# A change to a kernel

A Trainium2 kernel in raw Bass. Each change is traced through the code before it is run; then its result is given, and at the end why.

## The inputs

The reference program's inputs, by name, type and shape:

~~~text
x: float32 [32, 64, 128]
ctx_1024: float32 [32, 64, 128]
mask_Bx1x1xS2_bk0: bool [32, 1, 1, 64]
L0_xattn_Wq: float32 [128, 128]
L0_xattn_Wk: float32 [128, 128]
L0_xattn_Wv: float32 [128, 128]
L0_xattn_Wo: float32 [128, 128]
L0_ffn_router_w: float32 [16, 128]
L0_ffn_router_bias: float32 [16]
L0_ffn_up_proj: float32 [16, 128, 64]
L0_ffn_gate_proj: float32 [16, 128, 64]
L0_ffn_down_proj: float32 [16, 64, 128]
L0_ffn_sh_gate: float32 [128, 128]
L0_ffn_sh_up: float32 [128, 128]
L0_ffn_sh_down: float32 [128, 128]
~~~

## The kernel

This version passes the check below. Parts that the changes do not touch are left out, as marked.

~~~python
from contextlib import ExitStack
import numpy as np
import concourse.bass as bass
from concourse import mybir
F32 = mybir.dt.float32
F32R = mybir.dt.float32r
U8 = mybir.dt.uint8
U32 = mybir.dt.uint32
ALU = mybir.AluOpType
ACT = mybir.ActivationFunctionType
AX_X = mybir.AxisListType.X
P = 128
BATCHES, S, D = 32, 64, 128
HEADS, DK = 16, 8
TOKENS = BATCHES * S
TILES = TOKENS // P
BPT = P // S
HG = HEADS // 2
HQ = HG // 2
QROWS = HQ * DK
ROWS = BPT * QROWS
PAIRS = HEADS // 2
DV = DK + 1
PW = 32
EXPERTS, E_DIM = 16, 64
EPAIRS = EXPERTS // 2
UNITS = EPAIRS + 1
GT = 4
GROUPS = TILES // GT
GN = GT * P
SPREADS = 4
LN_EPS = 1e-5
# ... lines 33 to 38 stand in the diff
    with stack:
        def sb(name, shape, dt=F32):
            return stack.enter_context(nc.sbuf_tensor(name, shape, dt))
        def sem(name):
            return stack.enter_context(nc.semaphore(name))
        consts_sb = sb("consts_sb", [P, P + HQ + 2 * BPT + EXPERTS])
        ident_sb = consts_sb[:, 0:P]
# ... lines 46 to 52 left out
        w_moe_sb = sb("w_moe_sb", [P, W_MOE])
        w_hi = sb("w_hi", [P, W_MOE], F32R)
        w_lo = sb("w_lo", [P, W_MOE], F32R)
        x_sb = sb("x_sb", [P, TILES, D])
        q_all = sb("q_all", [P, TILES, 2, S])
        k_all = sb("k_all", [P, TILES, 2, S])
        v_all = sb("v_all", [P, TILES, BPT, PAIRS, 2, DV])
# ... lines 60 to 66 stand in the diff
        share_key = sb("share_key", [P, BATCHES])
        valid_key = sb("valid_key", [P, BATCHES])
        ones_sb = sb("ones_sb", [P, P])
# ... lines 70 to 83 left out
        neg_half = sb("neg_half", [P, GT])
        eps_sb = sb("eps_sb", [P, GT])
        pause = sb("pause", [P, 8])
        q_blk = [sb(f"q_blk{p}", [P, 2, BPT, S]) for p in range(2)]
        k_blk = [sb(f"k_blk{p}", [P, 2, HQ, S]) for p in range(2)]
        pvt_sb = sb("pvt_sb", [P, 2 * P])
        smax = [sb(f"smax{p}", [P, HEADS]) for p in range(2)]
        prob = [sb(f"prob{p}", [P, HEADS * S]) for p in range(2)]
        prob_t = [sb(f"prob_t{p}", [P, PAIRS, P]) for p in range(2)]
        inv_den = [sb(f"inv_den{p}", [P, HEADS]) for p in range(2)]
        att = [sb(f"att{p}", [P, HEADS, DK]) for p in range(2)]
        att_t = [sb(f"att_t{p}", [P, P]) for p in range(2)]
        stats2 = [sb(f"stats2_{p}", [P, 6]) for p in range(2)]
        mv2 = [sb(f"mv2_{p}", [P, 2]) for p in range(2)]
        veps2 = [sb(f"veps2_{p}", [P, 1]) for p in range(2)]
        bias2 = [sb(f"bias2_{p}", [P, 1]) for p in range(2)]
        rstd2 = [sb(f"rstd2_{p}", [P, 1]) for p in range(2)]
        xn2 = [sb(f"xn2_{p}", [P, D]) for p in range(2)]
        xt2 = [sb(f"xt2_{p}", [P, P]) for p in range(2)]
        top_v = sb("top_v", [P, TILES, 8])
        top_i = sb("top_i", [P, TILES, 8], U32)
        top_f = sb("top_f", [P, TILES, 2])
        gap = sb("gap", [P, TILES])
        half_tanh = sb("half_tanh", [P, TILES])
        w_top = sb("w_top", [P, TILES, 2])
        comb = sb("comb", [P, TILES, EXPERTS])
        comb_b = sb("comb_b", [P, TILES, EXPERTS])
        sig = [sb(f"sig{p}", [P, GN]) for p in range(2)]
        hid_u = [sb(f"hid_u{p}", [P, GN]) for p in range(2)]
        hid = [sb(f"hid{k}", [P, GN]) for k in range(2)] + [cmix_sb[1]]
        hid_hi = [sb(f"hid_hi{k}", [P, GN], F32R) for k in range(3)]
# ... lines 115 to 121 stand in the diff
        s_mask_col = sem("s_mask_col")
        s_mask_row = sem("s_mask_row")
        s_wproj = sem("s_wproj")
        s_wmoe = sem("s_wmoe")
# ... lines 126 to 152 left out
        s_q_sb = sem("s_q_sb")
        s_k = sem("s_k")
        s_k_sb = sem("s_k_sb")
        s_blk = sem("s_blk")
        s_score = [sem(f"s_score{g}") for g in range(2)]
        s_max = [sem(f"s_max{g}") for g in range(2)]
        s_sub = [sem(f"s_sub{g}") for g in range(2)]
        s_exp = [sem(f"s_exp{g}") for g in range(2)]
        s_pt = [sem(f"s_pt{h}") for h in range(2)]
        s_pt_sb = [sem(f"s_pt_sb{h}") for h in range(2)]
        s_pvt = sem("s_pvt")
        s_pvt_sb = sem("s_pvt_sb")
        s_pv = sem("s_pv")
        s_iden = sem("s_iden")
        s_att = sem("s_att")
        s_at = sem("s_at")
        s_at_sb = sem("s_at_sb")
        s_wo = sem("s_wo")
        s_x1 = sem("s_x1")
        s_stat2 = sem("s_stat2")
        s_mv2 = sem("s_mv2")
        s_veps2 = sem("s_veps2")
        s_rstd2 = sem("s_rstd2")
        s_bias2 = sem("s_bias2")
        s_xn2 = sem("s_xn2")
        s_xt2 = sem("s_xt2")
        s_xt2_hi = sem("s_xt2_hi")
        s_xt2_lo = sem("s_xt2_lo")
        s_w_hi = sem("s_w_hi")
        s_w_lo = sem("s_w_lo")
        s_logit = sem("s_logit")
# ... lines 184 to 193 stand in the diff
        s_spread = [sem(f"s_spread{k}") for k in range(SPREADS)]
        s_gate = sem("s_gate")
# ... lines 196 to 211 left out
        score_ps = [banks[5], banks[6], banks[3]]
        def score_bank(tile, g):
            return score_ps[(2 * tile + g) % 3]
        pt_ps = [banks[7], banks[0]]
        pvt_ps = banks[1][:, 0:2 * P]
        pv_ps = banks[1][:, 2 * P:]
# ... lines 218 to 229 stand in the diff
        def pipeline(eng, step):
            for t in range(LEAD + 1, TILES):
                step(t, t % 2, lambda lag: 0 <= t - lag < TILES)
        def expert_slots(eng, slot, first):
            for m in range(first, UNITS):
                slot(0, m)
            with eng.Fori(0, GROUPS - 1) as i:
                for m in range(UNITS):
                    slot(i + 1, m)
            for m in range(2):
                slot(GROUPS, m)
# ... lines 241 to 248 left out
        def hid_pieces(g, m):
            last_unit = isinstance(g, int) and (g, m) == (GROUPS, 0)
            return [slice(h * GN // 2, (h + 1) * GN // 2) for h in range(2)] if last_unit else [slice(0, GN)]
        def wait_hid(eng, g, m):
            if m == 0:
                eng.wait_ge(s_hid_u, g * UNITS + 1)
            elif m > 0:
# ... lines 256 to 273 stand in the diff
        block = stack.enter_context(nc.Block())
        @block.sync
        def _(sp):
            sp.dma_start(x_sb[:, 0:GT, :], x_view[:, 0:GT, :]).then_inc(s_x[0], 16)
            sp.dma_start(consts_sb[:, :], consts).then_inc(s_const, 16)
            for p in range(2):
                sp.dma_start(ctxt_sb[p][:, :], ctx_t[:, p * GN:(p + 1) * GN]).then_inc(s_ctxt[p], 16)
                sp.dma_start(ctx_sb[p][:, :, :], ctx_view[:, p * GT:(p + 1) * GT, :]).then_inc(s_ctx[p], 16)
                sp.dma_start(x_sb[:, (p + 1) * GT:(p + 2) * GT, :], x_view[:, (p + 1) * GT:(p + 2) * GT, :]).then_inc(s_x[p + 1], 16)
            sp.dma_start(x_sb[:, 3 * GT:, :], x_view[:, 3 * GT:, :]).then_inc(s_x[3], 16)
            for p in range(2):
                g = p + 2
                sp.wait_ge(s_ctxv, g - 1)
                sp.dma_start(ctx_sb[p][:, :, :], ctx_view[:, g * GT:(g + 1) * GT, :]).then_inc(s_ctx[p], 16)
# ... lines 288 to 302 stand in the diff
            def store_result(n):
                sp.wait_ge(s_y, n + 1)
                tiles = slice(n * GT, (n + 1) * GT) if n < GROUPS - 1 else last_half(n - (GROUPS - 1))
                sp.dma_start(out_view[:, tiles, :], x_sb[:, tiles, :]).then_inc(s_out, 16)
# ... lines 307 to 315 stand in the diff
            for n in range(GROUPS - 1, GROUPS + 1):
                store_result(n)
            sp.wait_ge(s_out, 16 * (GROUPS + 1))
        @block.gpsimd
        def _(pool):
            nc.gpsimd.memset(ones_sb[:, :], 1.0).then_inc(s_half, 1)
            nc.gpsimd.memset(neg_half[:, :], -0.5).then_inc(s_half, 1)
            nc.gpsimd.memset(eps_sb[:, :], LN_EPS).then_inc(s_half, 1)
# ... lines 324 to 370 left out
            pool.wait_ge(s_q_sb, GROUPS)
            pool.wait_ge(s_k_sb, GROUPS)
            LOW_WEIGHTS = ((0, 1, 2), (3, 4), (5, 6), (7, 8))
            def low_weights(u):
                cols = slice(u * W_UNIT, (u + 1) * W_UNIT)
# ... lines 376 to 409 stand in the diff
            act.dma_start(mrow8[:, :], mask_row.broadcast_to([P, TOKENS])).then_inc(s_mask_row, 16)
            act.dma_start(w_att_sb[:, :], w_att).then_inc(s_wproj, 16)
            def mask_row_of(g):
                nc.scalar.copy(mix_all[:, g * GT:(g + 1) * GT, :].rearrange("p t k -> p (t k)"),
                               mrow8[:, g * GN:(g + 1) * GN]).then_inc(s_mrow, 1)
# ... lines 415 to 425 left out
            def project(g, p):
# ... lines 427 to 434 left out
                else:
                    peel(step, LEAD)
                act.wait_ge(s_q, g + 1)
                nc.scalar.copy(q_all[:, g * GT:(g + 1) * GT, :, :].rearrange("p t g s -> p g t s"),
                               q_ps[:, :].rearrange("p (g t s) -> p g t s", g=2, t=GT)).then_inc(s_q_sb, 1)
                act.wait_ge(s_k, g + 1)
# ... lines 441 to 489 stand in the diff
            def silu(g, m):
                n, r = g * UNITS + m, m % 2
# ... lines 492 to 495 left out
            def high_part(g, m):
                n, k = g * UNITS + m, (m - 1) % 3
                wait_hid(act, g, m - 1)
                if exists(g, m, back=4):
# ... lines 500 to 508 stand in the diff
                    nc.scalar.copy(moe_t[:, :], moe_ps[:, :]).then_inc(s_moe_sb, 1)
                if exists(g, m):
                    silu(g, m)
# ... lines 512 to 531 stand in the diff
                nc.scalar.copy(moe_t[:, cols], moe_ps[:, cols]).then_inc(s_moe_sb, 1)
        @block.vector
        def _(dve):
            def norm1(g, p):
                dve.wait_ge(s_x[g], 16)
                for i in range(GT):
                    nc.vector.bn_stats(stats1[p][:, i, :], x_sb[:, g * GT + i, :]).then_inc(s_stat1, 1)
# ... lines 539 to 565 left out
            nc.vector.tensor_tensor(
                inv_half[:, :].rearrange("p (t b) -> p t b", b=BPT), inv_valid[:, :].rearrange("p (t b) -> p t b", b=BPT),
                half_mask_sb.rearrange("p (o b) -> p o b", o=1).broadcast_to([P, TILES, BPT]), ALU.mult).then_inc(s_ihalf, 1)
# ... lines 569 to 572 left out
            for e in range(2):
                rows = slice(e * S, (e + 1) * S)
# ... lines 575 to 647 stand in the diff
                    peel(step, LEAD)
                if g + 1 < GROUPS:
                    norm1(g + 1, 1 - p)
                dve.wait_ge(s_v, g + 1)
                for b in range(BPT):
                    rows = slice(b * S, (b + 1) * S)
                    share = share_key[rows, g * GT * BPT:(g + 1) * GT * BPT].rearrange("p (t b) -> p t b", b=BPT)
                    for e in range(2):
                        last = nc.vector.tensor_tensor(
# ... lines 657 to 688 left out
            def slot(g, m):
                if exists(g, m):
                    product(g, m)
                if exists(g, m, back=1):
                    low_part(g, m)
                if exists(g, m) and m > 0:
                    weighted(g, m)
# ... lines 696 to 716 stand in the diff
                nc.vector.tensor_tensor(rows, yt_half[h][:, 0:GN // 2].rearrange("p (t d) -> p t d", d=D), rows,
                                        ALU.add).then_inc(s_y, 1)
        @block.tensor
        def _(pe):
# ... lines 721 to 768 left out
            def values_as_rows(t):
                pe.wait_ge(s_pvt_sb, t + 1)
                for g in range(2):
                    last = nc.tensor.transpose(pv_ps[:, g * P:(g + 1) * P], pvt_sb[:, g * P:(g + 1) * P], ident_sb)
                last.then_inc(s_pv, 1)
            def attention_transposed(t, p):
                pe.wait_ge(s_att, t + 1)
                if t > 0:
                    pe.wait_ge(s_x1, t)
                nc.tensor.transpose(at_ps, att[p][:, :, :].rearrange("p h d -> p (h d)"), ident_sb).then_inc(s_at, 1)
            def output_projection(t, p):
                pe.wait_ge(s_at_sb, t + 1)
# ... lines 781 to 803 stand in the diff
                        for b in range(BPT):
                            last = nc.tensor.matmul(
# ... lines 806 to 861 stand in the diff
                project(g, g % 2, first=g == 0)
            def three_products(out, w_parts, moving_parts, start, stop):
                (wh, wl), (mh, ml) = w_parts, moving_parts
                for k, (w, moving) in enumerate(((wh, mh), (wh, ml), (wl, mh))):
                    last = nc.tensor.matmul(out, w, moving, start=start and k == 0, stop=stop and k == 2)
                return last
            def sums_as_rows():
# ... lines 869 to 879 stand in the diff
                if m == 0:
                    pe.wait_ge(s_xt2_lo, g * GT + GT)
                if isinstance(g, int):
                    pe.wait_ge(s_w_lo, m + 1)
                if exists(g, m, back=2):
                    pe.wait_ge(s_sig, n - back_to_buffer(m) + 1)
                three_products(gate_ps[r][:, :], (w_slice(w_hi, m, 0), w_slice(w_lo, m, 0)), x_parts(g),
                               True, True).then_inc(s_gate, 1)
            def up(g, m):
                n, r = g * UNITS + m, m % 2
                if exists(g, m, back=2):
                    pe.wait_ge(s_hid_u, n - back_to_buffer(m) + 1)
                three_products(up_ps[r][:, :], (w_slice(w_hi, m, 1), w_slice(w_lo, m, 1)), x_parts(g),
                               True, True).then_inc(s_up, 1)
            def x_parts(g):
                return xt2_hi[:, bass.ds(g * GN, GN)], xt2_lo[:, bass.ds(g * GN, GN)]
            def slot(g, m):
                if exists(g, m):
                    gate(g, m)
# ... lines 899 to 905 stand in the diff
                    u = (m - 2) % UNITS
                    if u == 0 and exists(g, m, back=UNITS):
                        pe.wait_ge(s_moe_sb, g)
                    for h, cols in enumerate(hid_pieces(g, m - 1)):
                        pe.wait_ge(s_hid_lo, n - 1 + h)
                        last = three_products(moe_ps[:, cols], (w_slice(w_hi, u, 2), w_slice(w_lo, u, 2)),
                                              (hid_hi[u % 3][:, cols], hid_lo[u % 3][:, cols]), u == 0,
                                              u == UNITS - 1 and cols.stop == GN)
# ... lines 914 to 939 stand in the diff
                    c = (h * GT // 2 + k) * P
                    last = nc.tensor.transpose(yt_half[h][:, k * P:(k + 1) * P], moe_t[:, c:c + P], ident_sb)
                last.then_inc(s_yt, 1)
# ... lines 943 to 950 left out
    gate = np.concatenate([a["L0_ffn_sh_gate"].T[:, None, :], pairs(a["L0_ffn_gate_proj"])], axis=1)
    up = np.concatenate([a["L0_ffn_sh_up"].T[:, None, :], pairs(a["L0_ffn_up_proj"])], axis=1)
    down = np.concatenate([a["L0_ffn_sh_down"].T[:, None, :],
                           a["L0_ffn_down_proj"].reshape(EPAIRS, P, D).transpose(1, 0, 2)], axis=1)
# ... lines 955 to 982 left out
~~~

## The check

Each version is built for the chip and then run in the instruction-level simulator with its race detector on. The run must end, and the outputs must be finite and agree with the reference within bounds. A version can fail by a data race, a semaphore race, a deadlock, NaN or inf, wrong values, a read of memory that it has not written, or a refusal by the build. The simulator fills memory that was never written with NaN and refuses most reads of bytes that still belong to an earlier tile. The race detector takes semaphore waits and drains, with what follows from them, as order. Queue order serves between TensorE's matmuls and transposes, except in the row-tile case below; on another engine it does not order a compute instruction's write after an earlier compute instruction's read, whatever the distance. It also counts as data races, when nothing orders them, two engines on one PSUM bank and 32-partition quadrant, reads included; two matmuls from different row tiles of one tiling mode into one bank and quadrant; and two Pool instructions in which different Q7 cores both read or both write the same 16 partitions, the cores being counted from each operand's start partition. A wait on an engine's compute instruction covers its earlier compute instructions. Most reads of SBUF or PSUM bytes last written under another tensor's name are refused, padding included.

## Change 1, to the kernel above

~~~diff
--- before.py
+++ after.py
@@ -33,6 +33,7 @@
 W_MOE = 3 * UNITS * P
 W_UNIT = 3 * P
 W_STEP = W_MOE // TILES
+PARTS = (slice(0, GT), slice(GT, 2 * GT), slice(2 * GT, TILES))
 SCORE_SCALE = float(DK) ** 0.5
 def build_program(nc, x, ctx_nat, ctx_t, mask_row, mask_col, w_att, w_moe, consts, out):
     stack = ExitStack()
@@ -60,7 +61,7 @@
         mix_all = sb("mix_all", [P, TILES, P])
         xt2_hi = sb("xt2_hi", [P, TOKENS], F32R)
         xt2_lo = sb("xt2_lo", [P, TOKENS], F32R)
-        comb_t = [sb(f"comb_t{h}", [P, P]) for h in range(2)]
+        comb_t = [sb(f"comb_t{h}", [(part.stop - part.start) * EXPERTS, P]) for h, part in enumerate(PARTS)]
         mrow8 = sb("mrow8", [P, TOKENS], U8)
         mcol8 = sb("mcol8", [P, TILES + BATCHES], U8)
         valid_col = sb("valid_col", [P, TILES])
@@ -115,7 +116,7 @@
         hid_lo = [sb(f"hid_lo{k}", [P, GN], F32R) for k in range(3)]
         moe_t = cmix_sb[0]
         spread = [mix_all[:, k * GT:(k + 1) * GT, :].rearrange("p t k -> p (t k)") for k in range(SPREADS)]
-        w_rows = nc.dram_tensor("w_rows", [2, EXPERTS, TILES // 2, P], F32).ap()
+        w_rows = nc.dram_tensor("w_rows", [EXPERTS, TILES, P], F32).ap()
         banks = [stack.enter_context(nc.psum_tensor(f"bank{i}", [P, GN], F32)) for i in range(8)]
         s_x = [sem(f"s_xload{g}") for g in range(GROUPS)]
         s_const = sem("s_const")
@@ -184,10 +185,10 @@
         s_top_v = sem("s_top_v")
         s_top_i = sem("s_top_i")
         s_top_f = sem("s_top_f")
-        s_route = [sem(f"s_route{h}") for h in range(2)]
+        s_route = [sem(f"s_route{h}") for h in range(len(PARTS))]
         s_tanh = sem("s_tanh")
         s_w_top = sem("s_w_top")
-        s_comb = [sem(f"s_comb{h}") for h in range(2)]
+        s_comb = [sem(f"s_comb{h}") for h in range(len(PARTS))]
         s_ct = sem("s_ct")
         s_ct_sb = sem("s_ct_sb")
         s_w_rows = sem("s_w_rows")
@@ -218,12 +219,12 @@
         at_ps, wo_ps, tail_ps = banks[2][:, 0:P], banks[2][:, P:2 * P], banks[4][:, 0:P]
         gate_ps = [banks[5], banks[7]]
         up_ps = [banks[6], banks[0]]
-        logit_ps = banks[4][:, P:P + EXPERTS]
-        ct_ps = [banks[3][:, 0:P], banks[2][:, 2 * P:3 * P]]
+        logit_ps = banks[2][:, 2 * P:2 * P + EXPERTS]
+        ct_ps = [banks[4][0:GT * EXPERTS, 2 * P:3 * P], banks[4][0:GT * EXPERTS, 2 * P:3 * P], banks[2][:, 0:P]]
         moe_ps = banks[3]
         yt_ps = banks[4]
         yt_half = [banks[4], banks[1]]
-        LEAD, TRAIL = -1, 4
+        LEAD = -1
         STEPS = 4
         def peel(step, t):
             step(t, t % 2, lambda lag: 0 <= t - lag < TILES)
@@ -256,18 +257,18 @@
                 eng.wait_ge(s_hid, g * EPAIRS + m)
             else:
                 eng.wait_ge(s_hid, g * EPAIRS + (m + 1))
-        def half_tiles(half):
-            return slice(half * TILES // 2, (half + 1) * TILES // 2)
-        def weigh_experts(ops, half):
-            tiles = half_tiles(half)
+        def weigh_experts(part):
+            tiles = PARTS[part]
             for k, dst in ((0, comb), (1, comb_b)):
-                last = ops.tensor_tensor(dst[:, tiles, :], dst[:, tiles, :],
-                                         w_top[:, tiles, k:k + 1].broadcast_to([P, TILES // 2, EXPERTS]), ALU.mult)
-            last.then_inc(s_route[half], 1)
-        def join_experts(eng, ops, half):
-            tiles = half_tiles(half)
-            eng.wait_ge(s_route[half], 1)
-            ops.tensor_tensor(comb[:, tiles, :], comb[:, tiles, :], comb_b[:, tiles, :], ALU.add).then_inc(s_comb[half], 1)
+                last = nc.gpsimd.tensor_tensor(dst[:, tiles, :], dst[:, tiles, :],
+                                               w_top[:, tiles, k:k + 1].broadcast_to([P, tiles.stop - tiles.start, EXPERTS]),
+                                               ALU.mult)
+            last.then_inc(s_route[part], 1)
+        def join_experts(pool, part):
+            tiles = PARTS[part]
+            pool.wait_ge(s_route[part], 1)
+            nc.gpsimd.tensor_tensor(comb[:, tiles, :], comb[:, tiles, :], comb_b[:, tiles, :], ALU.add)\
+                .then_inc(s_comb[part], 1)
         def w_slice(w, u, kind):
             c = (3 * u + kind) * P
             return w[:, c:c + P]
@@ -288,15 +289,15 @@
                 sp.wait_ge(s_v, g - 1)
                 sp.dma_start(ctxt_sb[p][:, :], ctx_t[:, g * GN:(g + 1) * GN]).then_inc(s_ctxt[p], 16)
             sp.dma_start(w_moe_sb[:, :], w_moe).then_inc(s_wmoe, 16)
-            def store_rows(half):
-                sp.wait_ge(s_ct_sb, half + 1)
-                sp.dma_start(w_rows[half].rearrange("e t k -> t e k"), comb_t[half][:, :]).then_inc(s_w_rows, 16)
+            def store_rows(part):
+                sp.wait_ge(s_ct_sb, part + 1)
+                sp.dma_start(w_rows[:, PARTS[part], :].rearrange("e t k -> t e k"), comb_t[part][:, :]).then_inc(s_w_rows, 16)
             def spread_weights(n):
                 g, pair = divmod(n, EPAIRS)
                 if n >= SPREADS:
                     sp.wait_ge(s_hid, n - SPREADS + 1)
                 for e in range(2):
-                    rows = w_rows[g // 2, 2 * pair + e, (g % 2) * GT:(g % 2 + 1) * GT, :]
+                    rows = w_rows[2 * pair + e, g * GT:(g + 1) * GT, :]
                     sp.dma_start(spread[n % SPREADS][e * E_DIM:(e + 1) * E_DIM, :],
                                  rows.rearrange("(o t) k -> o (t k)", o=1).broadcast_to([E_DIM, GN]))\
                         .then_inc(s_spread[n % SPREADS], 16)
@@ -307,9 +308,13 @@
             store_rows(0)
             sp.wait_ge(s_w_rows, 16)
             for n in range(GROUPS * EPAIRS):
+                if n == SPREADS:
+                    store_rows(1)
+                if n == EPAIRS:
+                    sp.wait_ge(s_w_rows, 32)
                 if n == EPAIRS + SPREADS:
-                    store_rows(1)
-                    sp.wait_ge(s_w_rows, 32)
+                    store_rows(2)
+                    sp.wait_ge(s_w_rows, 48)
                 spread_weights(n)
                 if n >= EPAIRS and n % EPAIRS == SPREADS + 1:
                     store_result(n // EPAIRS - 1)
@@ -376,34 +381,58 @@
                 pool.wait_ge(s_w_hi, min(TILES, -(-(u + 1) * W_UNIT // W_STEP)))
                 nc.gpsimd.tensor_tensor(w_lo[:, cols], w_moe_sb[:, cols], w_hi[:, cols].bitcast(F32),
                                         ALU.subtract).then_inc(s_w_lo, 1)
+            def high_weights(t):
+                cols = bass.ds(t * W_STEP, W_STEP)
+                nc.gpsimd.tensor_copy(w_hi[:, cols], w_moe_sb[:, cols]).then_inc(s_w_hi, 1)
+            def norm2(t, p):
+                pool.wait_ge(s_mv2, t + 1)
+                nc.gpsimd.tensor_tensor(veps2[p][:, :], mv2[p][:, 1:2], eps_sb[:, 0:1], ALU.add).then_inc(s_veps2, 1)
+                pool.wait_ge(s_veps2, t + 1)
+                nc.gpsimd.tensor_tensor(rstd2[p][:, :], veps2[p][:, :], neg_half[:, 0:1], ALU.pow).then_inc(s_rstd2, 1)
+                pool.wait_ge(s_rstd2, t + 1)
+                nc.gpsimd.tensor_scalar(bias2[p][:, :], mv2[p][:, 0:1], rstd2[p][:, :], -1.0, ALU.mult,
+                                        ALU.mult).then_inc(s_bias2, 1)
+            def low_tokens(t, p):
+                cols = bass.ds(t * P, P)
+                pool.wait_ge(s_xt2_hi, t + 1)
+                nc.gpsimd.tensor_tensor(xt2_lo[:, cols], xt2[p][:, :], xt2_hi[:, cols].bitcast(F32),
+                                        ALU.subtract).then_inc(s_xt2_lo, 1)
+            def weigh_part(part):
+                pool.wait_ge(s_w_top, part + 1)
+                weigh_experts(part)
+                join_experts(pool, part)
             def step(t, p, on):
                 if on(-2):
                     q_block(t + 2, p, first=False)
                 if on(2):
-                    pool.wait_ge(s_mv2, t - 1)
-                    nc.gpsimd.tensor_tensor(veps2[p][:, :], mv2[p][:, 1:2], eps_sb[:, 0:1], ALU.add).then_inc(s_veps2, 1)
-                    pool.wait_ge(s_veps2, t - 1)
-                    nc.gpsimd.tensor_tensor(rstd2[p][:, :], veps2[p][:, :], neg_half[:, 0:1],
-                                            ALU.pow).then_inc(s_rstd2, 1)
-                    pool.wait_ge(s_rstd2, t - 1)
-                    nc.gpsimd.tensor_scalar(bias2[p][:, :], mv2[p][:, 0:1], rstd2[p][:, :], -1.0, ALU.mult,
-                                            ALU.mult).then_inc(s_bias2, 1)
+                    norm2(t - 2, p)
+                if on(0):
+                    high_weights(t)
                 if on(-2):
                     k_blocks(t + 2, p)
-                elif t - (TILES - 2) < len(LOW_WEIGHTS):
-                    for u in LOW_WEIGHTS[t - (TILES - 2)]:
+                elif t == TILES - 2:
+                    for u in range(3):
                         low_weights(u)
-                if on(3):
-                    cols = bass.ds((t - 3) * P, P)
-                    pool.wait_ge(s_xt2_hi, t - 2)
-                    nc.gpsimd.tensor_tensor(xt2_lo[:, cols], xt2[1 - p][:, :], xt2_hi[:, cols].bitcast(F32),
-                                            ALU.subtract).then_inc(s_xt2_lo, 1)
+                elif t == TILES - 1:
+                    for u in range(3, 5):
+                        low_weights(u)
+                if on(4):
+                    low_tokens(t - 4, p)
+                if t in (2 * GT + 2, 3 * GT + 2):
+                    weigh_part(t // GT - 2)
+            pool.wait_ge(s_wmoe, 16)
             pipeline(pool, step)
-            for t in range(TILES, TILES + TRAIL):
-                peel(step, t)
-            pool.wait_ge(s_w_top, 2)
-            weigh_experts(nc.gpsimd, 1)
-            join_experts(pool, nc.gpsimd, 1)
+            norm2(TILES - 2, 0)
+            low_tokens(TILES - 4, 0)
+            low_weights(5)
+            low_weights(6)
+            low_tokens(TILES - 3, 1)
+            low_weights(7)
+            low_weights(8)
+            norm2(TILES - 1, 1)
+            low_tokens(TILES - 2, 0)
+            low_tokens(TILES - 1, 1)
+            weigh_part(2)
         @block.scalar
         def _(act):
             act.dma_start(mcol8[:, :], mask_col).then_inc(s_mask_col, 16)
@@ -441,49 +470,53 @@
                 nc.scalar.copy(k_all[:, g * GT:(g + 1) * GT, :, :].rearrange("p t g s -> p g t s"),
                                k_ps[:, :].rearrange("p (g t s) -> p g t s", g=2, t=GT)).then_inc(s_k_sb, 1)
             mask_ctx(0)
+            def transposed(t, p, h):
+                act.wait_ge(s_pt[h], t + 1)
+                nc.scalar.copy(prob_t[p][:, h * GT:(h + 1) * GT, :],
+                               pt_ps[h][:, :].rearrange("p (j q) -> p j q", q=P)).then_inc(s_pt_sb[h], 1)
+            def exponentials(t, p, g):
+                act.wait_ge(s_sub[g], t + 1)
+                nc.scalar.activation(prob[p][:, g * GN:(g + 1) * GN], prob[p][:, g * GN:(g + 1) * GN], ACT.Exp,
+                                     scale=SCORE_SCALE).then_inc(s_exp[g], 1)
+            def attention_to_sbuf(t, p):
+                act.wait_ge(s_at, t + 1)
+                nc.scalar.copy(att_t[p][:, :], at_ps[:, 0:P]).then_inc(s_at_sb, 1)
+            def normalized(t, p):
+                act.wait_ge(s_bias2, t + 1)
+                nc.scalar.activation(xn2[p][:, :], x_sb[:, bass.ds(t, 1), :].rearrange("p o d -> p (o d)"),
+                                     ACT.Identity, scale=rstd2[p][:, :], bias=bias2[p][:, :]).then_inc(s_xn2, 1)
+            def values_to_sbuf(t):
+                act.wait_ge(s_pvt, t + 1)
+                nc.scalar.copy(pvt_sb[:, :], pvt_ps).then_inc(s_pvt_sb, 1)
+            def tokens_to_sbuf(t, p):
+                act.wait_ge(s_xt2, t + 1)
+                cols = bass.ds(t * P, P)
+                nc.scalar.copy(xt2[p][:, :], tail_ps[:, 0:P])
+                nc.scalar.copy(xt2_hi[:, cols], tail_ps[:, 0:P]).then_inc(s_xt2_hi, 1)
             def step(t, p, on):
                 q = 1 - p
-                if isinstance(t, int) and t == TILES - 4:
-                    tanh_of(0)
+                if t in (2 * GT + 1, 3 * GT + 1):
+                    tanh_of(t // GT - 2)
                 if on(0):
-                    cols = bass.ds(t * W_STEP, W_STEP)
-                    nc.scalar.copy(w_hi[:, cols], w_moe_sb[:, cols]).then_inc(s_w_hi, 1)
-                def transposed(h):
-                    act.wait_ge(s_pt[h], t + 1)
-                    nc.scalar.copy(prob_t[p][:, h * GT:(h + 1) * GT, :],
-                                   pt_ps[h][:, :].rearrange("p (j q) -> p j q", q=P)).then_inc(s_pt_sb[h], 1)
-                def exponentials(g):
-                    act.wait_ge(s_sub[g], t + 2)
-                    nc.scalar.activation(prob[q][:, g * GN:(g + 1) * GN], prob[q][:, g * GN:(g + 1) * GN], ACT.Exp,
-                                         scale=SCORE_SCALE).then_inc(s_exp[g], 1)
+                    transposed(t, p, 0)
+                    transposed(t, p, 1)
+                if on(1):
+                    attention_to_sbuf(t - 1, q)
+                if on(2):
+                    normalized(t - 2, p)
+                if on(-1):
+                    exponentials(t + 1, q, 0)
                 if on(0):
-                    transposed(0)
+                    values_to_sbuf(t)
                 if on(3):
-                    act.wait_ge(s_xt2, t - 2)
-                    cols = bass.ds((t - 3) * P, P)
-                    nc.scalar.copy(xt2[q][:, :], tail_ps[:, 0:P])
-                    nc.scalar.copy(xt2_hi[:, cols], tail_ps[:, 0:P]).then_inc(s_xt2_hi, 1)
-                if on(0):
-                    transposed(1)
-                if on(1):
-                    act.wait_ge(s_at, t)
-                    nc.scalar.copy(att_t[q][:, :], at_ps[:, 0:P]).then_inc(s_at_sb, 1)
-                if on(2):
-                    act.wait_ge(s_bias2, t - 1)
-                    nc.scalar.activation(xn2[p][:, :], x_sb[:, bass.ds(t - 2, 1), :].rearrange("p o d -> p (o d)"),
-                                         ACT.Identity, scale=rstd2[p][:, :], bias=bias2[p][:, :]).then_inc(s_xn2, 1)
+                    tokens_to_sbuf(t - 3, q)
+                if t in (2 * GT + 3,):
+                    weights_to_sbuf(0)
                 if on(-1):
-                    exponentials(0)
-                if on(0):
-                    act.wait_ge(s_pvt, t + 1)
-                    nc.scalar.copy(pvt_sb[:, :], pvt_ps).then_inc(s_pvt_sb, 1)
-                if on(-1):
-                    exponentials(1)
-                if isinstance(t, int) and t == TILES - 1:
-                    weights_to_sbuf(0)
-            def tanh_of(half):
-                tiles = slice(half * TILES // 2, (half + 1) * TILES // 2)
-                act.wait_ge(s_top_f, (half + 1) * GROUPS // 2)
+                    exponentials(t + 1, q, 1)
+            def tanh_of(part):
+                tiles = PARTS[part]
+                act.wait_ge(s_top_f, tiles.stop // GT)
                 nc.scalar.activation(half_tanh[:, tiles], gap[:, tiles], ACT.Tanh, scale=0.5).then_inc(s_tanh, 1)
             for g in range(GROUPS):
                 project(g, g % 2)
@@ -500,9 +533,9 @@
                     act.wait_ge(s_down, n - 3)
                 for cols in hid_pieces(g, m):
                     nc.scalar.copy(hid_hi[k][:, cols], hid[k][:, cols]).then_inc(s_hid_hi, 1)
-            def weights_to_sbuf(half):
-                act.wait_ge(s_ct, half + 1)
-                nc.scalar.copy(comb_t[half][:, :], ct_ps[half]).then_inc(s_ct_sb, 1)
+            def weights_to_sbuf(part):
+                act.wait_ge(s_ct, part + 1)
+                nc.scalar.copy(comb_t[part][:, :], ct_ps[part]).then_inc(s_ct_sb, 1)
             def slot(g, m):
                 if m == 2 and exists(g, m, back=UNITS):
                     act.wait_ge(s_down, g * UNITS)
@@ -512,20 +545,33 @@
                 if exists(g, m, back=1):
                     high_part(g, m)
                 if isinstance(g, int) and (g, m) == (0, UNITS - 1):
-                    weights_to_sbuf(1)
-            act.wait_ge(s_wmoe, 16)
-            pipeline(act, step)
+                    weights_to_sbuf(2)
+            for t in range(LEAD + 1, TILES - 1):
+                peel(step, t)
+            t, p = TILES - 1, (TILES - 1) % 2
+            transposed(t, p, 0)
+            transposed(t, p, 1)
+            attention_to_sbuf(t - 1, 1 - p)
             silu(0, 0)
             silu(0, 1)
-            peel(step, TILES)
+            values_to_sbuf(t)
             high_part(0, 1)
+            tokens_to_sbuf(t - 3, 1 - p)
+            weights_to_sbuf(1)
+            normalized(t - 2, p)
             slot(0, 2)
-            peel(step, TILES + 1)
+            normalized(t - 1, 1 - p)
             slot(0, 3)
-            peel(step, TILES + 2)
+            attention_to_sbuf(t, p)
+            tokens_to_sbuf(t - 2, p)
             slot(0, 4)
-            tanh_of(1)
-            expert_slots(act, slot, 5)
+            normalized(t, p)
+            tokens_to_sbuf(t - 1, 1 - p)
+            slot(0, 5)
+            tokens_to_sbuf(t, p)
+            slot(0, 6)
+            tanh_of(2)
+            expert_slots(act, slot, 7)
             act.wait_ge(s_down, GROUPS * UNITS)
             for h in range(2):
                 cols = slice(h * GN // 2, (h + 1) * GN // 2)
@@ -575,73 +621,83 @@
                 nc.vector.tensor_copy(
                     v_all[rows, :, :, :, e, DK].rearrange("p t b j -> p (t b) j"),
                     share_key[rows, :].rearrange("p (c o) -> p c o", o=1).broadcast_to([S, BATCHES, PAIRS])).then_inc(s_vden, 1)
-            def top_two(half):
-                tiles = half_tiles(half)
-                shape = [P, TILES // 2, EXPERTS]
+            def top_two(part):
+                tiles = PARTS[part]
+                shape = [P, tiles.stop - tiles.start, EXPERTS]
                 iota_bc = iota_sb.rearrange("p (o e) -> p o e", o=1).broadcast_to(shape)
-                dve.wait_ge(s_top_f, (half + 1) * GROUPS // 2)
+                dve.wait_ge(s_top_f, tiles.stop // GT)
                 for k, dst in ((0, comb), (1, comb_b)):
                     nc.vector.tensor_tensor(dst[:, tiles, :], iota_bc, top_f[:, tiles, k:k + 1].broadcast_to(shape),
                                             ALU.is_equal)
-            def two_weights(half):
-                dve.wait_ge(s_tanh, half + 1)
+            def two_weights(part):
+                dve.wait_ge(s_tanh, part + 1)
                 for k, sign in ((0, -0.5), (1, 0.5)):
-                    last = nc.vector.tensor_scalar(w_top[:, half_tiles(half), k], half_tanh[:, half_tiles(half)], sign, 0.5,
+                    last = nc.vector.tensor_scalar(w_top[:, PARTS[part], k], half_tanh[:, PARTS[part]], sign, 0.5,
                                                    ALU.mult, ALU.add)
                 last.then_inc(s_w_top, 1)
+            def residual(t, p):
+                x1 = x_sb[:, t, :]
+                dve.wait_ge(s_wo, t + 1)
+                nc.vector.tensor_tensor(x1, x1, wo_ps[:, 0:D], ALU.add).then_inc(s_x1, 1)
+            def moments2(t, p):
+                dve.wait_ge(s_x1, t + 1)
+                nc.vector.memset(pause[:, 4 + p:5 + p], 0.0)
+                nc.vector.bn_stats(stats2[p][:, :], x_sb[:, t, :]).then_inc(s_stat2, 1)
+            def mean_and_variance(t, p):
+                dve.wait_ge(s_stat2, t + 1)
+                nc.vector.memset(pause[:, 6 + p:7 + p], 0.0)
+                nc.vector.bn_aggr(mv2[p][:, :], stats2[p][:, :]).then_inc(s_mv2, 1)
+            def largest(t):
+                dve.wait_ge(s_logit, t + 1)
+                nc.vector.max(top_v[:, t, :], logit_ps).then_inc(s_top_v, 1)
+            def largest_index(t, p):
+                dve.wait_ge(s_top_v, t + 1)
+                nc.vector.memset(pause[:, 2 + p:3 + p], 0.0)
+                nc.vector.max_index(top_i[:, t, :], top_v[:, t, :], logit_ps).then_inc(s_top_i, 1)
+                if t % GT == GT - 1:
+                    tiles = slice(t + 1 - GT, t + 1)
+                    nc.vector.tensor_tensor(gap[:, tiles], top_v[:, tiles, 1], top_v[:, tiles, 0], ALU.subtract)
+                    dve.wait_ge(s_top_i, t + 1)
+                    nc.vector.tensor_copy(top_f[:, tiles, :], top_i[:, tiles, 0:2]).then_inc(s_top_f, 1)
+            def attention(t, p):
+                pv = pv_ps.rearrange("p (j w) -> p j w", w=PW)[:, :, 0:2 * DV].rearrange("p j (e d) -> p j e d", e=2)
+                dve.wait_ge(s_pv, t + 1)
+                nc.vector.reciprocal(inv_den[p][:, :].rearrange("p (j e) -> p j e", e=2), pv[:, :, :, DK]).then_inc(s_iden, 1)
+                dve.wait_ge(s_iden, t + 1)
+                nc.vector.tensor_tensor(
+                    att[p][:, :, :].rearrange("p (j e) d -> p j e d", e=2), pv[:, :, :, 0:DK],
+                    inv_den[p][:, :].rearrange("p (j e o) -> p j e o", e=2, o=1).broadcast_to([P, PAIRS, 2, DK]),
+                    ALU.mult).then_inc(s_att, 1)
+            def below_maximum(t, p, g):
+                score = score_bank(t, g)[:, :].rearrange("p (h s) -> p h s", s=S)
+                dve.wait_ge(s_score[g], t + 1)
+                nc.vector.tensor_reduce(smax[p][:, g * HG:(g + 1) * HG], score, AX_X, ALU.max).then_inc(s_max[g], 1)
+                dve.wait_ge(s_max[g], t + 1)
+                nc.vector.tensor_tensor(
+                    prob[p][:, g * GN:(g + 1) * GN].rearrange("p (h s) -> p h s", s=S), score,
+                    smax[p][:, g * HG:(g + 1) * HG].rearrange("p (h o) -> p h o", o=1).broadcast_to([P, HG, S]),
+                    ALU.subtract).then_inc(s_sub[g], 1)
             def step(t, p, on):
                 q = 1 - p
                 if on(2):
-                    x1 = x_sb[:, bass.ds(t - 2, 1), :].rearrange("p o d -> p (o d)")
-                    dve.wait_ge(s_wo, t - 1)
-                    nc.vector.tensor_tensor(x1, x1, wo_ps[:, 0:D], ALU.add).then_inc(s_x1, 1)
-                if on(4):
-                    dve.wait_ge(s_logit, t - 3)
-                    nc.vector.max(top_v[:, t - 4, :], logit_ps).then_inc(s_top_v, 1)
+                    residual(t - 2, p)
+                if on(5):
+                    largest(t - 5)
                 if on(2):
-                    dve.wait_ge(s_x1, t - 1)
-                    nc.vector.memset(pause[:, 4 + p:5 + p], 0.0)
-                    nc.vector.bn_stats(stats2[p][:, :], x1).then_inc(s_stat2, 1)
-                if on(4):
-                    dve.wait_ge(s_top_v, t - 3)
-                    nc.vector.memset(pause[:, 2 + q:3 + q], 0.0)
-                    nc.vector.max_index(top_i[:, t - 4, :], top_v[:, t - 4, :], logit_ps).then_inc(s_top_i, 1)
+                    moments2(t - 2, p)
+                if on(5):
+                    largest_index(t - 5, q)
                 if on(2):
-                    dve.wait_ge(s_stat2, t - 1)
-                    nc.vector.memset(pause[:, 6 + p:7 + p], 0.0)
-                    nc.vector.bn_aggr(mv2[p][:, :], stats2[p][:, :]).then_inc(s_mv2, 1)
-                if on(4) and (t - 3) % GT == 0:
-                    tiles = slice(t - 3 - GT, t - 3)
-                    nc.vector.tensor_tensor(gap[:, tiles], top_v[:, tiles, 1], top_v[:, tiles, 0], ALU.subtract)
-                    dve.wait_ge(s_top_i, t - 3)
-                    nc.vector.tensor_copy(top_f[:, tiles, :], top_i[:, tiles, 0:2]).then_inc(s_top_f, 1)
+                    mean_and_variance(t - 2, p)
                 if on(1):
-                    pv = pv_ps.rearrange("p (j w) -> p j w", w=PW)[:, :, 0:2 * DV].rearrange("p j (e d) -> p j e d", e=2)
-                    dve.wait_ge(s_pv, t)
-                    nc.vector.reciprocal(inv_den[q][:, :].rearrange("p (j e) -> p j e", e=2), pv[:, :, :, DK]).then_inc(s_iden, 1)
-                    dve.wait_ge(s_iden, t)
-                    nc.vector.tensor_tensor(
-                        att[q][:, :, :].rearrange("p (j e) d -> p j e d", e=2), pv[:, :, :, 0:DK],
-                        inv_den[q][:, :].rearrange("p (j e o) -> p j e o", e=2, o=1).broadcast_to([P, PAIRS, 2, DK]),
-                        ALU.mult).then_inc(s_att, 1)
+                    attention(t - 1, q)
                 if on(-1):
-                    for g in range(2):
-                        score = score_bank(t + 1, g)[:, :].rearrange("p (h s) -> p h s", s=S)
-                        dve.wait_ge(s_score[g], t + 2)
-                        nc.vector.tensor_reduce(smax[q][:, g * HG:(g + 1) * HG], score, AX_X, ALU.max).then_inc(s_max[g], 1)
-                        dve.wait_ge(s_max[g], t + 2)
-                        nc.vector.tensor_tensor(
-                            prob[q][:, g * GN:(g + 1) * GN].rearrange("p (h s) -> p h s", s=S), score,
-                            smax[q][:, g * HG:(g + 1) * HG].rearrange("p (h o) -> p h o", o=1).broadcast_to([P, HG, S]),
-                            ALU.subtract).then_inc(s_sub[g], 1)
-                if isinstance(t, int) and t == TILES - 4:
-                    top_two(0)
-                if isinstance(t, int) and t == TILES - 3:
-                    two_weights(0)
-                if isinstance(t, int) and t == TILES - 2:
-                    dve.wait_ge(s_w_top, 1)
-                    weigh_experts(nc.vector, 0)
-                    join_experts(dve, nc.vector, 0)
+                    below_maximum(t + 1, q, 0)
+                    below_maximum(t + 1, q, 1)
+                if t in (2 * GT, 3 * GT):
+                    top_two(t // GT - 2)
+                if t in (2 * GT + 1, 3 * GT + 1):
+                    two_weights(t // GT - 2)
             for g in range(GROUPS):
                 p = g % 2
                 if g == GROUPS - 1:
@@ -696,21 +752,36 @@
                 if m == 3 and exists(g, m, back=UNITS):
                     result(g - 1)
             pipeline(dve, step)
-            peel(step, TILES)
+            t, p = TILES - 1, (TILES - 1) % 2
             product(0, 0)
+            residual(t - 1, 1 - p)
+            largest(t - 4)
+            moments2(t - 1, 1 - p)
+            largest_index(t - 4, p)
+            mean_and_variance(t - 1, 1 - p)
             product(0, 1)
-            peel(step, TILES + 1)
             low_part(0, 1)
             weighted(0, 1)
+            attention(t, p)
             slot(0, 2)
-            peel(step, TILES + 2)
+            largest(t - 3)
+            largest_index(t - 3, 1 - p)
             slot(0, 3)
-            peel(step, TILES + 3)
+            residual(t, p)
+            largest(t - 2)
+            moments2(t, p)
+            largest_index(t - 2, p)
+            mean_and_variance(t, p)
             slot(0, 4)
+            largest(t - 1)
+            largest_index(t - 1, 1 - p)
             slot(0, 5)
-            top_two(1)
-            two_weights(1)
-            expert_slots(dve, slot, 6)
+            largest(t)
+            largest_index(t, p)
+            slot(0, 6)
+            top_two(2)
+            two_weights(2)
+            expert_slots(dve, slot, 7)
             for h in range(2):
                 rows = x_sb[:, last_half(h), :]
                 dve.wait_ge(s_yt, GROUPS + h)
@@ -781,23 +852,24 @@
                 nc.tensor.matmul(wo_ps, att_t[p][:, :], wo_sb, start=True, stop=True).then_inc(s_wo, 1)
             def norm_transposed(t, p):
                 pe.wait_ge(s_xn2, t + 1)
-                if not (isinstance(t, int) and t < 1):
+                if t > 0:
+                    pe.wait_ge(s_xt2_hi, t)
+                nc.tensor.transpose(tail_ps, xn2[p][:, :], ident_sb).then_inc(s_xt2, 1)
+            def router(t, p, summed):
+                pe.wait_ge(s_xt2_hi, t + 1)
+                pe.wait_ge(s_x1, summed)
+                if t > 0:
                     pe.wait_ge(s_top_i, t)
-                nc.tensor.transpose(tail_ps, xn2[p][:, :], ident_sb).then_inc(s_xt2, 1)
-            def router(t, p):
-                pe.wait_ge(s_xt2_hi, t + 1)
                 nc.tensor.matmul(logit_ps, ones_sb[:, :], bias_row_sb, start=True, stop=False)
                 nc.tensor.matmul(logit_ps, xt2[p][:, :], wr_sb, start=False, stop=True).then_inc(s_logit, 1)
-            def step(t, p, on):
-                q = 1 - p
-                once = isinstance(t, int)
-                def transposes(h):
-                    pe.wait_ge(s_exp[h], t + 1)
-                    for j in range(GT):
-                        c = (h * GT + j) * P
-                        last = nc.tensor.transpose(pt_ps[h][:, j * P:(j + 1) * P], prob[p][:, c:c + P], ident_sb)
-                    last.then_inc(s_pt[h], 1)
-                def values(h):
+            def transposes(t, p, h):
+                pe.wait_ge(s_exp[h], t + 1)
+                for j in range(GT):
+                    c = (h * GT + j) * P
+                    last = nc.tensor.transpose(pt_ps[h][:, j * P:(j + 1) * P], prob[p][:, c:c + P], ident_sb)
+                last.then_inc(s_pt[h], 1)
+            def values(t, p):
+                for h in range(2):
                     pe.wait_ge(s_pt_sb[h], t + 1)
                     for c in range(GT):
                         j = h * GT + c
@@ -806,56 +878,51 @@
                                 pvt_ps[c * PW:c * PW + 2 * DV, h * P + b * S:h * P + (b + 1) * S],
                                 v_all[:, t, b, j, :, :].rearrange("p e d -> p (e d)"),
                                 prob_t[p][:, j, b * S:(b + 1) * S], start=True, stop=True, tile_position=(0, c * PW))
-                    return last
-                def scores():
-                    for j in range(2):
-                        for g in range(2):
-                            freed = 2 * (t + 1) + g - 3
-                            if j == 0 and freed >= 0:
-                                pe.wait_ge(s_sub[freed % 2], freed // 2 + 1)
-                            rows = slice(g * ROWS, (g + 1) * ROWS)
-                            last = nc.tensor.matmul(score_bank(t + 1, g)[:, j * HQ * S:(j + 1) * HQ * S],
-                                                    q_blk[q][rows, j, :, :].rearrange("p b s -> p (b s)"),
-                                                    k_blk[q][rows, j, :, :].rearrange("p h s -> p (h s)"),
-                                                    start=True, stop=True, tile_position=(g * ROWS, 0))
-                            if j == 1:
-                                last.then_inc(s_score[g], 1)
-                if on(-1):
-                    pe.wait_ge(s_blk, t + 2)
-                    if t == 0:
-                        pe.wait_ge(s_q_sb, GROUPS)
-                    scores()
-                else:
-                    pe.wait_ge(s_sub[0], TILES)
-                    gate(0, 0)
-                if on(0):
-                    transposes(0)
+                last.then_inc(s_pvt, 1)
+            def scores(t, p):
+                for j in range(2):
+                    for g in range(2):
+                        freed = 2 * t + g - 3
+                        if j == 0 and freed >= 0:
+                            pe.wait_ge(s_sub[freed % 2], freed // 2 + 1)
+                        rows = slice(g * ROWS, (g + 1) * ROWS)
+                        last = nc.tensor.matmul(score_bank(t, g)[:, j * HQ * S:(j + 1) * HQ * S],
+                                                q_blk[p][rows, j, :, :].rearrange("p b s -> p (b s)"),
+                                                k_blk[p][rows, j, :, :].rearrange("p h s -> p (h s)"),
+                                                start=True, stop=True, tile_position=(g * ROWS, 0))
+                        if j == 1:
+                            last.then_inc(s_score[g], 1)
+            def step(t, p, on):
+                q = 1 - p
+                pe.wait_ge(s_blk, t + 2)
+                if t == 0:
+                    pe.wait_ge(s_q_sb, GROUPS)
+                scores(t + 1, q)
                 if on(1):
-                    if once and t == 1:
+                    if t == 1:
                         pe.wait_ge(s_v_sb, GROUPS)
                     values_as_rows(t - 1)
+                if on(0):
+                    transposes(t, p, 0)
+                    transposes(t, p, 1)
+                if on(4):
+                    router(t - 4, p, t - 1)
+                if t == 2 * GT + 3:
+                    weights_as_rows(0)
                 if on(3):
                     norm_transposed(t - 3, q)
-                if not on(-1):
-                    pe.wait_ge(s_sub[1], TILES)
-                    up(0, 0)
-                if on(0):
-                    transposes(1)
                 if on(1):
                     attention_transposed(t - 1, q)
-                if on(3):
-                    router(t - 3, q)
-                if on(1):
-                    output_projection(t - 1, q)
                 if on(0):
                     if t == 0:
                         pe.wait_ge(s_vden, 2)
                     if t % GT == 0:
                         pe.wait_ge(s_v_sb, t // GT + 1)
-                    values(0)
-                    values(1).then_inc(s_pvt, 1)
-                if once and t == TILES - 1:
-                    weights_as_rows(0)
+                    values(t, p)
+                if on(1):
+                    output_projection(t - 1, q)
+                if t == 2 * GT + 3:
+                    pe.wait_ge(s_ct_sb, 1)
             for g in range(GROUPS):
                 if g == GROUPS - 1:
                     peel(step, LEAD)
@@ -869,11 +936,11 @@
                 for k in range(GT):
                     last = nc.tensor.transpose(yt_ps[:, k * P:(k + 1) * P], moe_t[:, k * P:(k + 1) * P], ident_sb)
                 last.then_inc(s_yt, 1)
-            def weights_as_rows(half):
-                pe.wait_ge(s_comb[half], 1)
-                if half == 1:
+            def weights_as_rows(part):
+                pe.wait_ge(s_comb[part], 1)
+                if part == 2:
                     pe.wait_ge(s_x1, TILES)
-                nc.tensor.transpose(ct_ps[half], comb[:, half_tiles(half), :].rearrange("p t e -> p (t e)"),
+                nc.tensor.transpose(ct_ps[part], comb[:, PARTS[part], :].rearrange("p t e -> p (t e)"),
                                     ident_sb).then_inc(s_ct, 1)
             def gate(g, m):
                 n, r = g * UNITS + m, m % 2
@@ -899,7 +966,8 @@
                     up(g, m)
                 down(g, m)
                 if isinstance(g, int) and (g, m) == (0, UNITS - 1):
-                    weights_as_rows(1)
+                    pe.wait_ge(s_top_i, TILES)
+                    weights_as_rows(2)
             def down(g, m):
                 n = g * UNITS + m
                 if exists(g, m, back=2):
@@ -914,26 +982,53 @@
                     last.then_inc(s_down, 1)
                     if u == 0 and exists(g, m, back=UNITS):
                         sums_as_rows()
-            pipeline(pe, step)
+            for t in range(LEAD + 1, TILES - 1):
+                peel(step, t)
+            t, p = TILES - 1, (TILES - 1) % 2
+            pe.wait_ge(s_sub[0], TILES)
+            gate(0, 0)
+            transposes(t, p, 0)
+            values_as_rows(t - 1)
+            pe.wait_ge(s_sub[1], TILES)
+            up(0, 0)
+            router(t - 4, p, t - 1)
+            transposes(t, p, 1)
+            weights_as_rows(1)
+            norm_transposed(t - 3, 1 - p)
+            attention_transposed(t - 1, 1 - p)
+            pe.wait_ge(s_pt_sb[0], TILES)
             gate(0, 1)
-            values_as_rows(TILES - 1)
-            norm_transposed(TILES - 3, 1)
+            values(t, p)
             up(0, 1)
-            attention_transposed(TILES - 1, 1)
-            router(TILES - 3, 1)
-            output_projection(TILES - 1, 1)
+            output_projection(t - 1, 1 - p)
             gate(0, 2)
-            norm_transposed(TILES - 2, 0)
             up(0, 2)
-            router(TILES - 2, 0)
-            pe.wait_ge(s_ct_sb, 1)
+            values_as_rows(t)
             down(0, 2)
             gate(0, 3)
-            norm_transposed(TILES - 1, 1)
+            router(t - 3, 1 - p, t)
             up(0, 3)
+            pe.wait_ge(s_ct_sb, 2)
+            norm_transposed(t - 2, p)
+            pe.wait_ge(s_top_i, t - 2)
+            attention_transposed(t, p)
             down(0, 3)
-            router(TILES - 1, 1)
-            expert_slots(pe, slot, 4)
+            gate(0, 4)
+            router(t - 2, p, t)
+            output_projection(t, p)
+            up(0, 4)
+            norm_transposed(t - 1, 1 - p)
+            down(0, 4)
+            gate(0, 5)
+            router(t - 1, 1 - p, TILES)
+            up(0, 5)
+            norm_transposed(t, p)
+            down(0, 5)
+            gate(0, 6)
+            router(t, p, TILES)
+            up(0, 6)
+            down(0, 6)
+            expert_slots(pe, slot, 7)
             for h in range(2):
                 pe.wait_ge(s_moe_sb, GROUPS + h)
                 for k in range(GT // 2):
~~~

### Trace

1. The hunks in order:
 - `PARTS` is (0:4, 4:8, 8:16). `comb_t` has shapes [64,P], [64,P], [128,P]. `w_rows` becomes [EXPERTS, TILES, P].
 - `s_route` and `s_comb` now have three entries each.
 - `logit_ps` moves to bank 2 columns 256:272. `ct_ps` is bank 4 columns 256:384 (64 rows, twice) and bank 2 columns 0:128.
 - `weigh_experts` and `join_experts` run on Pool only.
 - SP gets three row stores. Pool takes `high_weights`, with `norm2`, `low_tokens` and `weigh_part` rearranged.
 - ACT, DVE and PE get unrolled steps and a hand-written tail.

2. Banks. Bank 2 holds `at_ps` 0:128, `wo_ps` 128:256, `logit_ps` 256:272 and, for part 2, `ct_ps` 0:128. Bank 4 holds `tail_ps` 0:128 and `ct_ps` 256:384. Every writer is PE. Readers of bank 2 are ACT (`attention_to_sbuf`, and at the end `weights_to_sbuf(2)`), DVE `residual`, and DVE `largest`/`largest_index`. Each PE write to bank 2 must follow all earlier reads, and ACT and DVE reads of bank 2 must not overlap.

3. Steady PE step t: scores(t+1), values_as_rows(t-1), transposes(t), router(t-4), norm_transposed(t-3), attention_transposed(t-1), values(t), output_projection(t-1).
 - router(t-4) waits `s_xt2_hi` t-3, `s_x1` t-1 and `s_top_i` t-4. The last earlier bank 2 write is output_projection(t-2), read by residual(t-2), which gives `s_x1` = t-1. Closed. The ACT read of att(t-2) precedes output_projection(t-2) through `s_at_sb`.
 - attention_transposed(t-1) waits `s_att` t and `s_x1` t-1. Does anything order the DVE read of logits(t-4) before this write? DVE step t runs residual(t-2), largest(t-5), largest_index(t-5), then attention(t-1), which raises `s_att` to t. logits(t-4) are read only in DVE step t+1.

4. So attention_transposed(t-1) writes bank 2 after router(t-4) on PE, with logits(t-4) unread until DVE step t+1. In step t+1 DVE does residual(t-1), which waits `s_wo` >= t. That is output_projection(t-1), later than attention_transposed(t-1) on PE and behind `s_at_sb` >= t, the ACT read. Then largest(t-4) reads bank 2 after every PE write of step t. The next PE write to bank 2 is router(t-3) in step t+1, which waits `s_top_i` >= t-3, meaning logits(t-4) read. Closed. Are the data intact? The transpose and wo matmul clear has_written for the bank, not data, and logit's accumulation pair is adjacent on PE. Closed.

5. `largest_index` reads `logit_ps`, and `s_top_i` covers both reads. Could a DVE read of bank 2 meet ACT's? ACT attention_to_sbuf(t-1) reads between attention_transposed(t-1) and output_projection(t-1). DVE residual(t-1) and largest(t-4) come after `s_wo` t. The next ACT read follows attention_transposed(t), after router(t-3), which waits `s_top_i`. Closed. First trips: router starts at t=4, largest(0) at DVE t=5; `on(5)` matches.

6. Bank 4. norm_transposed(t-3) waits `s_xn2` and `s_xt2_hi` t-3, the ACT reads of the prior tile. Both ACT copies read `tail_ps`; waiting on the second covers the first. At t=11, weights_as_rows(0) writes bank 4 columns 256:384 after router(7), which waited `s_xt2_hi` 8. norm_transposed(8) then writes bank 4 while ACT weights_to_sbuf(0) may only read later.

7. In ACT step 11, tokens_to_sbuf(8) waits `s_xt2` 9, then weights_to_sbuf(0) reads bank 4. The preceding PE write is norm_transposed(8), ordered by that earlier wait. The next is norm_transposed(9) in step 12, and `pe.wait_ge(s_ct_sb, 1)` at the end of step 11 closes it. Does that wait block a needed producer? ACT step 11 needs values_to_sbuf(11), from PE values(11), issued before the wait. exponentials(12,0) needs DVE below_maximum(12), from scores(12), issued first in PE step 11. Closed.

8. Timing of part 0. logits 0..3 are read at DVE steps 5..8; `top_f` is written at t=8, `s_top_f` = 1. top_two(0) sits at the end of step 8. ACT tanh at t=9 waits 1. DVE two_weights at step 9 waits `s_tanh` 1. Pool weigh_part(0) sits at t=10 and waits `s_w_top` 1. PE at 11 waits `s_comb[0]`. `s_w_top` was issued after top_two on DVE, so comb writes are covered. Part 1: logits 4..7 at steps 9..12, top_f at 12, tanh 13, weights 13, Pool at 14, PE tail t=15. `s_top_f` 2 agrees.

9. Within two_weights, the Pool reading of `mcol`-independent `w_top` is ordered by `s_w_top`. Pool `weigh_experts` writes comb and comb_b, then waits `s_route`. The in-place operands start at partition 0, so the cores match. Zero-stride broadcasts are sources only.

10. Pool `high_weights(t)` writes `w_hi` F32R by tensor_copy. W_MOE = 3456, W_STEP = 216. `pool.wait_ge(s_wmoe, 16)` precedes. low_weights(u) waits `s_w_hi` min(16, ceil((u+1)*384/216)): u=2 needs 6; u=4 needs 9; u=8 needs 16. At t=14, `on(0)` has done 15 copies. `s_w_hi` and `s_w_lo` have one incrementer each. Does PE see w_hi? gate waits `s_w_lo` m+1, and low_weights(m) waited `s_w_hi` on Pool, so it follows.

11. Pool `pipeline` is range(0,16). Calls for t=0..15: norm2(t-2) to 13, low_tokens(t-4) to 11. Tail: norm2(14), low(12), low(13), norm2(15), low(14), low(15). The counts meet 16.
 - norm2(t-2,p) overwrites `bias2[p]`/`rstd2[p]`, last read by ACT normalized(t-4). Does an edge exist? It waits `s_mv2` t-1, from DVE bn(t-2) through `s_x1` t-1, `s_wo` t-1. In PE order output_projection(t-2) in step t-1 follows norm_transposed(t-4) in step t-1, which waited `s_xn2` t-3. Closed for steady steps.
 - Tail norm2(14) against normalized(12): residual(14) waits `s_wo` 15, output_projection(14), after norm_transposed(12) waiting `s_xn2` 13. Closed. norm2(15) against normalized(13): output_projection(15) is issued after norm_transposed(13) with `s_xn2` 14. Closed.

12. `xt2[p]` buffers: tokens_to_sbuf(t-3,q) writes xt2[q], last used by tile t-5: router(t-5) on PE and low_tokens(t-5) on Pool. PE router(t-5) is in step t-1, before norm_transposed(t-3) in step t, whose `s_xt2` ACT waits for. Closed. Pool low_tokens(t-5) runs at Pool step t-1. What orders it? ACT step t waits `s_bias2` t-1 in normalized(t-2), from Pool norm2(t-2) in Pool step t, after low_tokens(t-5) in step t-1. A wait covers earlier Pool ones. ACT runs normalized(t-2) before tokens_to_sbuf(t-3). Closed.

13. The tail of that pair: tokens_to_sbuf(12) in ACT's t=15 against low_tokens(10), Pool step 14. Before it ACT did normalized(12) in step 14, not normalized(13), since the order is now tokens_to_sbuf(12), then weights_to_sbuf(1), then normalized(13). normalized(12) waited `s_bias2` 13, from Pool step 14 norm2(12), which precedes low_tokens(10) at the end of that step.
 - Other edges: norm_transposed(12) waits `s_xn2` 13, no more. But weights_as_rows(1) precedes it on PE and waits `s_comb[1]`, whose join is in Pool step 14 after low_tokens(10). Closed.
 - tokens(13): low_tokens(11) is in Pool step 15. normalized(14) precedes on ACT, waiting `s_bias2` 15 = norm2(14), after step 15. Closed.
 - tokens(14): low_tokens(12). normalized(15) waits `s_bias2` 16 = norm2(15), after low_tokens(12) and (13). That closes tokens(15) too.

14. `xn2[p]`: normalized(t-2) against norm_transposed(t-4) is ordered by `s_bias2`, from `s_wo`, as in step 11.

15. Tail bank 2 and bank 4. router(11), with `s_x1` 14 and `s_top_i` 11. weights_as_rows(1) writes bank 4 after router(11)'s `s_xt2_hi` 12. norm_transposed(12) then writes bank 4. ACT tokens(12), weights_to_sbuf(1). norm_transposed(13) waits `s_ct_sb` 2. Closed. attention_transposed(14) waits `s_x1` 14.
 output_projection(14), router(12) (`s_x1` 15, `s_top_i` 12). attention_transposed(15) waits `s_att` 16, `s_x1` 15 and explicitly `s_top_i` 13, so logits(12) are read. router(13) waits `s_x1` 15, `s_top_i` 13, but ACT's read of att(15) at `at_ps` is not waited until output_projection(15), issued after it.

16. Is router(13)'s bank 2 write then unordered with ACT attention_to_sbuf(15)? router(13) waits `s_xt2_hi` 14, tokens_to_sbuf(13), and ACT issues attention_to_sbuf(15) just before it, so the wait covers it. DVE largest(13) reads after residual(15), `s_wo` 16. output_projection(15) writes before that read. router(14) waits `s_x1` 16, `s_top_i` 14. router(15) waits `s_top_i` 15. Closed.

17. Tail deadlock. DVE product(0,0) waits ACT silu(0,0) and up(0,0); PE issues gate(0,0) and up(0,0) before router(11), which needs `s_top_i` 11 from DVE step 15. DVE attention(15) needs values_as_rows(15), behind up(0,2) on PE; up(0,2) has a `s_hid_u` wait for product(0,0), done. gate(0,2) waits silu(0,0). down(0,2) needs `s_hid_lo` from low_part(0,1), before attention(15). router(12) needs `s_top_i` 12, already read. attention(15) follows, then slot(0,2) on DVE: product(0,2), and ACT slot(0,2) follows normalized(13), whose bias2 comes from Pool step 15. `weighted` needs `s_spread`, from rows 0, stored early. down(0,3) needs hid_lo of unit 2, from ACT slot(0,3) after normalized(14): norm2(14) follows residual(14), early. The PE gate(0,3) and up(0,3) precede. DVE largest(12) sits before slot(0,3); router(12) needs xt2_hi 13, before. output_projection(15) needs ACT attention_to_sbuf(15), after slot(0,3): silu(0,3) needs gate(0,3). Closed. DVE residual(15) waits it, and slot(0,3) is before.

18. Bank 1, 5-7 and 0: gate_ps[1] is bank 7 = `pt_ps[0]`; gate(0,1) waits `s_pt_sb[0]` 16. up_ps[1] is bank 0 = `pt_ps[1]`; values(15) waits `s_pt_sb[1]` 16 before up(0,1). gate(0,0) on bank 5: score_bank(15,0) is (30)%3=0, bank 5, freed by `s_sub[0]` 16; up(0,0) on bank 6, (31)%3=1, by `s_sub[1]`. score_bank(14,1) is bank 3, long free. moe_ps bank 3 closed.
 Bank 1: values_as_rows(t-1) writes after the ACT read (`s_pvt_sb`); the DVE read of pv precedes values(t) by attention_transposed's `s_att`. values(15) follows attention_transposed(14) with `s_att` 15. Closed.

19. SP. store_rows(1) at n=4, with `s_w_rows` 32 awaited before n=8, and store_rows(2) at n=12, wait 48 before group 2's rows. n=8..15 is group 1, part 1. n=12 needs `s_hid` 9, while store_rows(2) waits `s_ct_sb` 3, from PE slot(0,8), after down(0,8). This does not need spreads 12 on. store_rows(1) at n=4 needs ct_sb 2 at ACT tail, after high_part(0,1), before any weighted(0,5). Spreads overwrite `mix_all` slices: n<4 uses all 16 tiles' mix columns, with `mix_all` last read during projection, before. DMA source [64,P] against `w_rows[:, 0:4, :]` as "t e k" matches 64 rows, and tile-major row order t*16+e agrees. `s_w_rows` in-flight increments 16, 32, 48 are separated by waits.

20. weights_as_rows(2) writes bank 2 0:128 after `s_top_i` 16 and `s_x1` 16. Output shape [128,128] from 8*16 columns. For parts 0 and 1 the input is [128,64], output [64,128]; moving is P columns. Legal. ACT slot(0,8) reads it. Pool weigh_part(2) waits `s_w_top` 3, from DVE before slot(0,7), and precedes PE slot(0,8). ACT tanh_of(2) waits `s_top_f` 4, PARTS stop 16//4, after slot(0,6); DVE largest(15) is before slot(0,6), needing router(15), after down(0,5) and gate(0,6). Closed. down(0,6) needs DVE low_part of unit 5, in slot(0,6) after largest(15); router(15) precedes down(0,6). Closed.
 In down(0,5), hid_lo of unit 4 comes from DVE slot(0,5), after largest(14), needing router(14), before. ACT high_part(0,5) is after normalized(15) and tokens(14), needing norm_transposed(14), issued before down(0,4). tokens(15) sits before ACT slot(0,6), and norm_transposed(15) precedes down(0,5). Closed. yt bank 4 is used from group 1 on.

21. Gate needs x: `s_xt2_lo` is waited only at m == 0, value 4 for g=0. Group 3 needs 16, all from Pool. Low_tokens for the first group are early. DVE same-engine reads: moments2 waits `s_x1`; two_weights' outputs are waited by others. The `gap` subtract reads `top_v` through the `s_top_v` wait. `residual(t)` uses integer slices, equal addresses. ACT `tanh_of` reads `gap`, covered by the later `s_top_f`. `pause` columns are written repeatedly on DVE only, as before, with semaphore waits between.

22. The riskiest access is router(13) writing bank 2 beside ACT's read of att(15), closed by `pe.wait_ge(s_xt2_hi, t + 1)`. Parts of `project`, `low_part` and `q_block` are left out, leaving some doubt over edges once carried by ACT's `s_w_hi` and by the old ACT order. No printed line shows a fault, so a pass is forecast.

Verdict before the run: it passes the check (chance of passing: 71 in 100).

### Result

The version passed the check. It also gave the right result on a Trainium2 chip.

## Why change 1 passed

A near version failed with a data race:

~~~text
PsumBankConflict: PSUM bank conflict (core 0): DVE READ(bank2) and the earlier PE WRITE(bank2) both use PSUM bank 2, partitions 0-31, and nothing orders them: the earlier instruction is PE instruction #707 and engine DVE is only synchronized with PE instructions through #702.
Prior Instruction I-2721 :  PE Matmult wait:S[s_x1]>=15 out=[dt.float32@bank2_set:[[512, 128], [1, 128]]] in=[dt.float32@consts_sb_set:[[152, 128], [1, 128]], dt.float32@att1_set:[[128, 128], [1, 128]]] start_tensor_calc=True stop_tensor_calc=True is_transpose=True tile_size=(128, 128) tile_position=(0, 0)  update:S[s_at]++1
[cut]
~~~

From that version to this one:

~~~diff
--- before.py
+++ after.py
@@ -768,8 +768,8 @@
             largest_index(t - 3, 1 - p)
             slot(0, 3)
+            residual(t, p)
             largest(t - 2)
+            moments2(t, p)
             largest_index(t - 2, p)
-            residual(t, p)
-            moments2(t, p)
             mean_and_variance(t, p)
             slot(0, 4)
@@ -1011,4 +1011,5 @@
             pe.wait_ge(s_ct_sb, 2)
             norm_transposed(t - 2, p)
+            pe.wait_ge(s_top_i, t - 2)
             attention_transposed(t, p)
             down(0, 3)
~~~

Bank 2 holds `at_ps`, `wo_ps` and `logit_ps`, so a PE write there and DVE's reads must be ordered, one way or the other. The message and the stated check give the rule: two engines on one bank and quadrant need an order, reads included. The PSUM page says the same.

The weakest place is the hand-written tail. PE issues `router(t - 3, 1 - p, t)` (tile 12), `up(0, 3)`, `norm_transposed(t - 2, p)`, then `attention_transposed(t, p)`. The last waits `s_att` 16 and `s_x1` 15. DVE raises both before `largest(t - 3)`, so neither covers the reads of tile 12's logits. `pe.wait_ge(s_top_i, t - 2)`, value 13, does.

The near version lacked that line. Its message names a PE transpose of `att1` with `wait:S[s_x1]>=15`, which is `attention_transposed(15)`, #707. DVE was synchronized through #702. Counting back over one transpose and three `up` products gives `router(12)`'s last matmul. The reader is therefore likely `largest(12)` or `largest_index(12)`.

The DVE reorder closes a neighbouring hazard, not run alone: with `largest(t - 2)` first, `output_projection(t, p)`, issued after `router(13)`, could write bank 2 during the read. Now `residual(t, p)` waits `s_wo` 16 first, and `router(14)` waits `s_top_i` 14.

The trace in hindsight. The forecast was right. Step 15 decided it, closing `attention_transposed(15)` by `s_top_i` 13; step 16 closed `largest(13)` behind `s_wo` 16. Step 22 ranked another pair riskiest.

Step 13, "waits `s_xn2` 13, no more": `norm_transposed(12)` also waits `s_xt2_hi` 12.
Step 17, "down(0,3) needs hid_lo of unit 2": it waits `s_hid_lo` 2, unit 1, from `slot(0, 2)`.
Step 20, "down(0,6) needs DVE low_part of unit 5, in slot(0,6)": it waits 5, unit 4, from `slot(0, 5)`. Step 20, "hid_lo of unit 4 comes from DVE slot(0,5)": `down(0, 5)` waits 4, unit 3, from `slot(0, 4)`.

The waits through `back_to_buffer` in step 17 rested on left-out lines. The result settles the doubt over left-out edges for the simulator.

To carry over. When PSUM outputs are moved into one shared bank and the last pipeline steps are unrolled by hand, check each PE write to that bank against every other engine's latest read, and confirm that the awaited increment comes after that read in the reader's queue.
